# A change to a kernel

A Trainium2 kernel in raw Bass. Each change is traced through the code before it is run; then its result is given, and at the end why.

## The inputs

From the reference program:

~~~python
kernel_name = 'mk_prb_d1_jaxref_r8_f050e0'
~~~

The reference program's inputs, by name, type and shape:

~~~text
L0_attn_x: float32 [2, 1024, 128]
L0_attn_Wq: float32 [128, 128]
L0_attn_Wk: float32 [128, 128]
L0_attn_Wv: float32 [128, 128]
L0_attn_g_scale: float32 []
L0_ffn_g1: float32 [128]
L0_ffn_g2: float32 [128]
L0_ffn_wq: float32 [128, 128]
L0_ffn_wk: float32 [128, 32]
L0_ffn_wv: float32 [128, 32]
L0_ffn_wo: float32 [128, 128]
L0_ffn_gate: float32 [128, 4]
L0_ffn_w1: float32 [4, 128, 384]
L0_ffn_w2: float32 [4, 384, 128]
L0_ffn_w3: float32 [4, 128, 384]
~~~

## The kernel

This version passes the check below. Parts that the changes do not touch are left out, as marked.

~~~python
from contextlib import ExitStack
import concourse.bass as bass
from concourse import mybir
F32 = mybir.dt.float32
BF16 = mybir.dt.bfloat16
ALU = mybir.AluOpType
ACT = mybir.ActivationFunctionType
AX = mybir.AxisListType
ds = bass.ds
P = 128
BATCH, SEQ, DIM = 2, 1024, 128
TILES = BATCH * SEQ // P
SEQ_TILES = SEQ // P
CT = 4
CHUNKS = TILES // CT
CHUNK = CT * P
HEADS, KV_HEADS, HD = 16, 4, 8
GROUP = 4
GROUPS = HEADS // GROUP
ITERS = BATCH * GROUPS
PARTS = 4
HEAD_COLS = PARTS * HD
# ... lines 23 to 26 left out
QK_HEADS = 2 * HEADS
ROPE_HEADS = HEADS + KV_HEADS
QK_COLS, ROPE_COLS, V_COLS = 2 * DIM, ROPE_HEADS * HD, DIM + KV_HEADS * HD
EXPERTS, HIDDEN = 4, 384
HT = HIDDEN // P
# ... lines 32 to 34 left out
BANK = 512
SLOT = 2 * BANK
COS_STEPS = [(j, h, 1) for j in range(SEQ_TILES) for h in range(GROUP)]
CAUSAL_STEPS = ([(j, h, 1) for j in range(4) for h in range(GROUP)]
                + [(j, h, 2) for j in (4, 5) for h in (0, 2)] + [(6, 0, 4), (7, 0, 4)])
STEPS = len(COS_STEPS) + len(CAUSAL_STEPS)
MAX_PIECES = [(t, p) for t in range(SEQ_TILES) for p in range(1 + t // 4)]
COS_JOBS = ([("out_causal", 0, 0), ("out_causal", 1, 0)]
            + [("max", h, n) for h in (0, 1) for n in range(len(MAX_PIECES))] + [("neg_max", 0, 0)]
            + [("max", h, n) for h in (2, 3) for n in range(len(MAX_PIECES))] + [("neg_max", 1, 0)])
CAUSAL_JOBS = [("cos", 0, 0), ("cos", 1, 0), ("out_cos", 0, 0), ("out_cos", 1, 0), ("key", 0, 0), ("query", 0, 0)]
# ... lines 46 to 49 left out
JOBS = len(COS_JOBS) + len(CAUSAL_JOBS)
FIRST_JOBS = 4
# ... lines 52 to 55 left out
def build(nc, x, wq_cos, wk_cos, wv_cos, g_scale, g1, g2, wq, wk, wv, wo, gate, w1, w2, w3,
          cos_table, sin_table, out):
    ctx = ExitStack()
    with ctx:
        def sb(name, shape, dt=F32):
            return ctx.enter_context(nc.sbuf_tensor(name, shape, dt))
        def sem(name):
            return ctx.enter_context(nc.semaphore(name))
        x_tok = sb("x_tok", [P, TILES * DIM])
        xn = sb("xn", [P, TILES * DIM])
        w_qk = sb("w_qk", [P, QK_COLS + ROPE_COLS])
        w_v = sb("w_v", [P, V_COLS])
        w_o = sb("w_o", [P, DIM])
        w_gate = sb("w_gate", [P, EXPERTS])
        w_1 = sb("w_1", [P, EXPERTS, HIDDEN])
        w_3 = sb("w_3", [P, EXPERTS, HIDDEN])
        w_2 = sb("w_2", [P, EXPERTS * HT, DIM])
        g1_col, g2_col, g_col = sb("g1_col", [P, 1]), sb("g2_col", [P, 1]), sb("g_col", [P, 1])
        cos_t = sb("cos_t", [P, SEQ_TILES * HD])
        sin_t = sb("sin_t", [P, SEQ_TILES * HD])
        ident = sb("ident", [P, P])
# ... lines 77 to 79 left out
        stat = sb("stat", [P, TILES, 6])
        s_mean, s_diff, s_var = sb("s_mean", [P, TILES]), sb("s_diff", [P, TILES]), sb("s_var", [P, TILES])
        roots = sb("roots", [P, 2, TILES])
        scales = sb("scales", [P, 2, TILES])
        parts_cos = sb("parts_cos", [P, TILES * QK_HEADS * HEAD_COLS], BF16)
        parts_rope = sb("parts_rope", [P, TILES * ROPE_HEADS * HEAD_COLS + P - HEAD_COLS], BF16)
        v_cos = sb("v_cos", [P, TILES * DIM])
        v_causal = sb("v_causal", [P, TILES * KV_HEADS * HD])
        q_cos_t = sb("q_cos_t", [P, GROUP, SEQ], BF16)
        k_cos_t = sb("k_cos_t", [P, GROUP, SEQ], BF16)
        q_causal_t = sb("q_causal_t", [P, GROUP, SEQ], BF16)
        k_causal_t = sb("k_causal_t", [P, SEQ], BF16)
        parts_t = {n: sb(f"parts_t_{n}", [P, SEQ], BF16) for n in ("q_cos", "k_cos", "query", "key")}
        neg_max_t = sb("neg_max_t", [2 * SEQ_TILES, 2, P], BF16)
        v_cos_pad = sb("v_cos_pad", [P, SEQ_TILES, GROUP, 32])
        v_causal_pad = sb("v_causal_pad", [P, SEQ_TILES, 32])
        neg_piece = sb("neg_piece", [P, GROUP, SEQ_TILES, 2])
# ... lines 97 to 104 stand in the diff
            return room[:, start:start + size]
        xn_stage = part(0, CHUNK)
        xn_t = part(512, CHUNK)
        squares = part(1024, CT * QK_COLS)
        unit = part(2048, CT * QK_COLS)
        rope_in = part(3072, CT * ROPE_COLS)
        rope_a = part(3712, CT * ROPE_COLS)
        rope_b = part(4352, CT * ROPE_COLS)
        norms = part(4992, CT * QK_HEADS)
        inv_norms = part(5120, CT * QK_HEADS)
# ... lines 115 to 124 stand in the diff
        g_cmp = sb("g_cmp", [P, 6, TILES])
        comb = sb("comb", [P, TILES * EXPERTS])
        ps = ctx.enter_context(nc.psum_tensor("ps", [P, 8, BANK], F32))
        acc = ps[:, 4:6, :]
        aux = [ps[:, 6 + i, :] for i in range(2)]
        aux_b = [a.bitcast(BF16) for a in aux]
        def slot(n):
            return ps[:, 2 * (n % 2):2 * (n % 2) + 2, :].rearrange("p b n -> p (b n)")
        s_x = [sem(f"x_landed{i}") for i in range(CHUNKS)]
        s_wqkv, s_small, s_w_rest, s_rope_t = sem("wqkv_landed"), sem("small_landed"), sem("rest_landed"), sem("tables_landed")
        s_const, s_clear, s_rows = sem("constants_made"), sem("buffers_cleared"), sem("rows_cleared")
        s_wscaled = sem("weights_scaled")
        s_dve0, s_stats, s_root0 = sem("dve_steps_stats"), sem("stats_made"), sem("roots_made")
        s_xn, s_xn_saved = sem("xn_staged"), sem("xn_saved")
        s_xt_ps, s_xt, s_proj = sem("xt_in_psum"), sem("xt_ready"), sem("projected")
        s_sq, s_vc, s_nsq, s_nroot = sem("squares_ready"), sem("v_copied"), sem("norm_squares_ready"), sem("norms_ready")
        s_dve1, s_rin, s_rope = sem("dve_steps_proj"), sem("rope_input_ready"), sem("rope_steps")
        s_again = sem("high_parts_again")
        s_hi, s_mid, s_res, s_lo = sem("high_parts"), sem("middle_parts"), sem("residues"), sem("low_parts")
        s_sc, s_pr = sem("scores_ready"), sem("probs_ready")
        s_pv, s_accfree = sem("key_tiles_used"), sem("acc_copied")
        s_fill, s_free = sem("aux_filled"), sem("aux_read")
# ... lines 147 to 154 stand in the diff
            s = slot(n)
            if not causal or j < 4:
                return s[:, (j * P if causal else 0):SEQ].unsqueeze(1)
            width = SEQ - j * P
            if heads == 2:
                return s.rearrange("p (h n) -> p h n", h=2)[:, :, 0:width]
            return s[:, 0:heads * width].rearrange("p (h n) -> p h n", h=heads)
        @block.sync
        def _(sp):
            for c in range(CHUNKS):
                b, t0 = divmod(c * CT, SEQ_TILES)
                src = x[b, t0 * P:(t0 + CT) * P, :].rearrange("(t p) d -> p t d", p=P)
                dst = x_tok[:, c * CHUNK:(c + 1) * CHUNK].rearrange("p (t d) -> p t d", t=CT)
                sp.dma_start(dst, src).then_inc(s_x[c], 16)
            sp.dma_start(w_1[:, :, :], w1.rearrange("e i h -> i e h")).then_inc(s_w_rest, 16)
            sp.dma_start(w_3[:, :, :], w3.rearrange("e i h -> i e h")).then_inc(s_w_rest, 16)
            sp.dma_start(w_2[:, :, :], w2.rearrange("e (h i) d -> i (e h) d", i=P)).then_inc(s_w_rest, 16)
            sp.dma_start(w_o[:, :], wo).then_inc(s_w_rest, 16)
            sp.dma_start(w_gate[:, :], gate).then_inc(s_w_rest, 16)
            def lay_out(signal, src, dst, windows, heads):
# ... lines 175 to 179 left out
            def lay_out_cos(base):
                sp.wait_ge(s_free, base + 3)
                lay_out("q_cos", "q_cos", q_cos_t, Q_WINDOWS, range(GROUP))
                sp.wait_ge(s_free, base + 4)
# ... lines 184 to 186 left out
            with sp.Fori(0, ITERS) as it:
                base = it * JOBS + FIRST_JOBS
                sp.wait_ge(s_free, base + 2)
                sp.wait_ge(s_sc, it * STEPS + 1)
# ... lines 191 to 193 left out
                for a in range(2):
                    sp.wait_ge(s_free, base + (COS_JOBS.index(("neg_max", a, 0)) + 3))
# ... lines 196 to 198 left out
            for name in ("q_cos", "k_cos"):
                sp.wait_ge(s_laid[name], (ITERS + 2) * LAID[name])
            for c in range(CHUNKS):
                b, t0 = divmod(c * CT, SEQ_TILES)
                dst = out[b, t0 * P:(t0 + CT) * P, :].rearrange("(t p) d -> p t d", p=P)
                sp.wait_ge(s_f3["y_used"], (c + 1) * EXPERTS + 2)
                sp.dma_start(dst, x_tok[:, c * CHUNK:(c + 1) * CHUNK].rearrange("p (t d) -> p t d", t=CT))\
                  .then_inc(s_f3["stored"], 16)
            sp.wait_ge(s_f3["stored"], 16 * CHUNKS)
        @block.gpsimd
        def _(pool):
            pool.memset(ident[:, :], 0.0).then_inc(s_const, 1)
# ... lines 211 to 214 left out
            for m in (ident, ident_b):
                pool.affine_select(out=m[:, :], in_=m[:, :], compare_op=ALU.not_equal, fill=1.0,
                                   base=0, pattern=[[-1, P]], channel_multiplier=1).then_inc(s_const, 1)
            pool.affine_select(out=mask_q[:, :], in_=mask_q[:, :], compare_op=ALU.is_ge, fill=MASKED,
                               base=0, pattern=[[-1, P]], channel_multiplier=1).then_inc(s_const, 1)
            pool.affine_select(out=mask_k[:, :], in_=mask_k[:, :], compare_op=ALU.is_ge, fill=MASKED,
                               base=0, pattern=[[1, P]], channel_multiplier=-1).then_inc(s_const, 1)
# ... lines 222 to 237 left out
            with pool.Fori(0, CHUNKS) as c:
                pool.wait_ge(s_xn, CT * c + CT)
                pool.tensor_copy(xn[:, ds(c * CHUNK, CHUNK)], xn_stage).then_inc(s_xn_saved, 1)
                pool.wait_ge(s_rin, c + 1)
                pool.wait_ge(s_lo, 2 * c + 1)
                heads = CT * ROPE_HEADS
# ... lines 244 to 250 left out
                pool.tensor_tensor(r_a, r_in, cos_c.unsqueeze(2).to_broadcast([P, CT, ROPE_HEADS, HD]),
                                   ALU.mult).then_inc(s_rope, 1)
                for to, of in ((0, half), (half, 0)):
                    pool.tensor_tensor(r_b[:, :, :, to:to + half], r_in[:, :, :, of:of + half],
                                       sin_c[:, :, to:to + half].unsqueeze(2)
                                       .to_broadcast([P, CT, ROPE_HEADS, half]), ALU.mult).then_inc(s_rope, 1)
                pool.wait_ge(s_rope, 4 * c + 3)
                pool.tensor_tensor(rope_a, rope_a, rope_b, ALU.add).then_inc(s_rope, 1)
                for n, (flat, count) in enumerate(((parts_cos, CT * QK_HEADS), (parts_rope, CT * ROPE_HEADS))):
                    pool.wait_ge(s_hi, 2 * c + (n + 1))
                    words = flat[:, ds(c * (count * HEAD_COLS), count * HEAD_COLS)].bitcast(F32)\
                        .rearrange("p (h w) -> p h w", w=HEAD_COLS // 2)
                    pool.tensor_copy(words[:, :, 3 * HD // 2:], words[:, :, 0:HD // 2]).then_inc(s_again, 1)
            with pool.Fori(0, ITERS) as it:
                b, g = it // GROUPS, it % GROUPS
                pool.wait_ge(s_pv, it * (2 * SEQ_TILES) + (TILE_CREDIT - SEQ_TILES))
                src = v_cos[:, ds(b * (SEQ_TILES * DIM) + g * (GROUP * HD), SEQ_TILES * DIM - (GROUPS - 1) * GROUP * HD)]
                for t in range(SEQ_TILES):
                    one = src[:, t * DIM:t * DIM + GROUP * HD].rearrange("p (h d) -> p h d", h=GROUP)
                    ins = pool.tensor_copy(v_cos_pad[:, t, :, 0:HD], one)
                ins.then_inc(s_va, 1)
                pool.wait_ge(s_pv, it * (2 * SEQ_TILES) + TILE_CREDIT)
                width = KV_HEADS * HD
                src = v_causal[:, ds(b * (SEQ_TILES * width) + g * HD, SEQ_TILES * width - (KV_HEADS - 1) * HD)]
# ... lines 275 to 296 stand in the diff
                    (w_qk[:, 0:128], wq_cos), (w_qk[:, 128:256], wk_cos), (w_qk[:, 256:384], wq),
                    (w_qk[:, 384:416], wk), (w_v[:, 0:128], wv_cos), (w_v[:, 128:160], wv))):
                act.dma_start(dst, src).then_inc(s_wqkv, 16)
            act.dma_start(g1_col[:, :], g1).then_inc(s_small, 16)
            act.dma_start(g2_col[:, :], g2).then_inc(s_small, 16)
            act.dma_start(g_col[:, :], g_scale).then_inc(s_small, 16)
            act.dma_start(cos_t[:, :], cos_table).then_inc(s_rope_t, 16)
            act.dma_start(sin_t[:, :], sin_table).then_inc(s_rope_t, 16)
            act.wait_ge(s_stats, 1)
            act.activation(roots[:, :, :], roots[:, :, :], ACT.Sqrt).then_inc(s_root0, 1)
            def copy_xt(c):
                act.wait_ge(s_xt_ps, c + 1)
                act.wait_ge(s_proj, c + 1)
                act.activation(xn_t, ps[:, 6, :], ACT.Copy).then_inc(s_xt, 1)
            def project_chunk(c, more):
                act.wait_ge(s_proj, c + 2)
                act.wait_ge(s_nsq, c + 1)
                act.activation(squares.rearrange("p (t n) -> p t n", t=CT), ps[:, 0:CT, 0:QK_COLS],
                               ACT.Square).then_inc(s_sq, 1)
                v_ps = ps[:, 4:6, 0:2 * V_COLS].rearrange("p b (t n) -> p b t n", t=2)
                act.activation(v_cos[:, ds(c * CHUNK, CHUNK)].rearrange("p (b t n) -> p b t n", b=2, t=2),
                               v_ps[:, :, :, 0:DIM], ACT.Copy).then_inc(s_vc, 1)
# ... lines 319 to 327 left out
                act.activation(a_parts[:, :, 0, :], unit_h, ACT.Copy).then_inc(s_hi, 1)
# ... lines 329 to 331 left out
                act.activation(r_parts[:, :, 0, :], rope_h, ACT.Copy).then_inc(s_hi, 1)
                act.wait_ge(s_res, 3 * c + (RES_CREDIT + 2))
                act.activation(a_parts[:, :, 1, :], unit_h, ACT.Copy).then_inc(s_mid, 1)
                act.wait_ge(s_res, 3 * c + (RES_CREDIT + 3))
                act.activation(r_parts[:, :, 1, :], rope_h, ACT.Copy).then_inc(s_mid, 1)
            copy_xt(0)
            with act.Fori(0, CHUNKS - 1) as c:
                project_chunk(c, more=True)
            project_chunk(CHUNKS - 1, more=False)
            with act.Fori(0, ITERS) as it:
                for n, (j, h, heads) in enumerate(COS_STEPS + CAUSAL_STEPS):
                    causal = n >= len(COS_STEPS)
                    tile = j + SEQ_TILES * causal
                    if h == 0:
                        act.wait_ge(s_pv, it * (2 * SEQ_TILES) + (tile - 1 + TILE_CREDIT))
                    act.wait_ge(s_sc, it * STEPS + (n + 2))
# ... lines 348 to 367 stand in the diff
            with act.Fori(0, CHUNKS) as c:
                for k in range(EXPERTS * HT):
                    act.wait_ge(s_f3["up"], c * (EXPERTS * HT) + (k + 1))
                    act.wait_ge(s_f3["h"], c * (EXPERTS * HT) + (k + 1))
                    act.activation(gated[k % 2], ps[:, k % 2, :], ACT.Silu).then_inc(s_f3["silu"], 1)
        @block.vector
        def _(dve):
            step0 = [0]
            def link(ins):
                step0[0] += 1
# ... lines 378 to 386 stand in the diff
            dve.memset(parts_rope[:, TILES * ROPE_HEADS * HEAD_COLS:], 0.0).then_inc(s_clear, 1)
            for t in range(TILES):
                dve.wait_ge(s_x[t // CT], 16)
                ins = dve.bn_stats(stat[:, t, :], x_tok[:, t * DIM:(t + 1) * DIM])
            link(ins)
            dve.tensor_tensor(s_mean[:, :], stat[:, :, 1], stat[:, :, 4], ALU.add).then_inc(s_dve0, 1)
            dve.tensor_tensor(s_diff[:, :], stat[:, :, 1], stat[:, :, 4], ALU.subtract).then_inc(s_dve0, 1)
            step0[0] += 2
            link(dve.tensor_tensor(s_var[:, :], stat[:, :, 2], stat[:, :, 5], ALU.add))
            link(dve.tensor_tensor(s_diff[:, :], s_diff[:, :], s_diff[:, :], ALU.mult))
            link(dve.scalar_tensor_tensor(out=s_var[:, :], in0=s_diff[:, :], scalar=DIM / 4.0, in1=s_var[:, :],
                                          op0=ALU.mult, op1=ALU.add))
            dve.tensor_scalar(s_mean[:, :], s_mean[:, :], 0.5, None, ALU.mult).then_inc(s_dve0, 1)
            step0[0] += 1
            link(dve.tensor_scalar(roots[:, 0, :], s_var[:, :], 1.0 / DIM, LN_EPS, ALU.mult, ALU.add))
            link(dve.reciprocal(roots[:, 1, :], roots[:, 0, :]))
            link(dve.tensor_tensor(roots[:, 1, :], roots[:, 1, :], s_var[:, :], ALU.mult))
            dve.tensor_scalar(roots[:, 1, :], roots[:, 1, :], 1.0 / DIM, RMS_EPS, ALU.mult, ALU.add).then_inc(s_stats, 1)
            dve.wait_ge(s_wqkv, 96)
            dve.wait_ge(s_small, 48)
            dve.tensor_scalar(w_qk[:, 256:384], w_qk[:, 256:384], g1_col[:, :], float(HD) ** -0.5,
                              ALU.mult, ALU.mult).then_inc(s_wscaled, 1)
            dve.tensor_scalar(w_qk[:, 384:416], w_qk[:, 384:416], g1_col[:, :], None, ALU.mult).then_inc(s_wscaled, 1)
# ... lines 410 to 413 left out
            def stage_xn(c):
                for t in range(CT):
                    dve.tensor_scalar(xn_stage[:, t * DIM:(t + 1) * DIM],
                                      x_tok[:, ds(c * CHUNK + t * DIM, DIM)],
                                      s_mean[:, ds(c * CT + t, 1)], scales[:, 0, ds(c * CT + t, 1)],
                                      ALU.subtract, ALU.mult).then_inc(s_xn, 1)
            def project_chunk(c, more):
# ... lines 421 to 424 left out
                dve.tensor_tensor(rope_in.rearrange("p (t n) -> p t n", t=CT), ps[:, 0:CT, QK_COLS:QK_COLS + ROPE_COLS],
                                  r1.unsqueeze(2).to_broadcast([P, CT, ROPE_COLS]), ALU.mult).then_inc(s_rin, 1)
                v_ps = ps[:, 4:6, 0:2 * V_COLS].rearrange("p b (t n) -> p b t n", t=2)
                dve.wait_ge(s_vc, c + 1)
                dve.tensor_tensor(v_causal[:, ds(c * (CT * KV_HEADS * HD), CT * KV_HEADS * HD)]
                                  .rearrange("p (b t n) -> p b t n", b=2, t=2), v_ps[:, :, :, DIM:V_COLS],
                                  r1.rearrange("p (b t) -> p b t", b=2).unsqueeze(3)
                                  .to_broadcast([P, 2, 2, KV_HEADS * HD]), ALU.mult).then_inc(s_dve1, 1)
# ... lines 433 to 438 left out
                dve.tensor_scalar(inv_q, inv_q, g_col[:, :], None, ALU.mult).then_inc(s_dve1, 1)
                dve.wait_ge(s_dve1, 4 * c + 4)
                dve.tensor_tensor(unit.rearrange("p (t h d) -> p t h d", t=CT, d=HD),
                                  ps[:, 0:CT, 0:QK_COLS].rearrange("p t (h d) -> p t h d", d=HD),
                                  inv_norms.rearrange("p (t h) -> p t h", t=CT).unsqueeze(3)
                                  .to_broadcast([P, CT, QK_HEADS, HD]), ALU.mult).then_inc(s_res, 1)
# ... lines 445 to 463 left out
            def empty_slot(base, index, kind, a, b, it):
                k = index % 2
                dve.wait_ge(s_fill, base + (index + 1))
                if kind in ("cos", "query", "key"):
                    name = ("q_cos", "k_cos")[a] if kind == "cos" else kind
                    rows = HEAD_COLS if kind == "key" else P
                    for signal in ("query0", "query1") if kind == "query" else (name,):
                        dve.wait_ge(s_laid[signal], (it + 1) * LAID[signal])
                    dve.tensor_copy(parts_t[name][0:rows, :], aux_b[k][0:rows, :]).then_inc(s_free, 1)
                elif kind == "neg_max":
                    dve.wait_ge(s_laid[f"neg_max{a}"], (it + 1) * LAID[f"neg_max{a}"])
                    dve.tensor_copy(neg_max_t[:, a, :], aux_b[k][0:2 * SEQ_TILES, 0:P]).then_inc(s_free, 1)
                elif kind == "max":
                    t, piece = MAX_PIECES[b]
# ... lines 478 to 496 stand in the diff
            for n in range(2):
                empty_slot(0, n, "cos", n, 0, 0)
            project_chunk(CHUNKS - 1, more=False)
            empty_slot(0, 2, "key", 0, 0, 0)
            empty_slot(0, 3, "query", 0, 0, 0)
# ... lines 502 to 564 stand in the diff
            pairs = [(i, j) for i in range(EXPERTS) for j in range(i + 1, EXPERTS)]
            for n, (i, j) in enumerate(pairs):
                ins = dve.tensor_tensor(g_cmp[:, n, :], g_exp[:, :, i], g_exp[:, :, j], ALU.is_ge)
            link2(ins)
            for n, (i, j) in enumerate(pairs):
                link2(dve.tensor_tensor(g_rank[:, :, j], g_rank[:, :, j], g_cmp[:, n, :], ALU.add))
                link2(dve.tensor_tensor(g_rank[:, :, i], g_rank[:, :, i], g_cmp[:, n, :], ALU.subtract))
            for i in range(EXPERTS):
                link2(dve.tensor_scalar(g_rank[:, :, i], g_rank[:, :, i], float(EXPERTS - 1 - i), 2.0,
                                        ALU.add, ALU.is_lt))
            link2(dve.tensor_tensor(g_exp[:, :, :], g_exp[:, :, :], g_rank[:, :, :], ALU.mult))
            link2(dve.tensor_reduce(g_max, g_exp[:, :, :], AX.X, ALU.add))
            link2(dve.reciprocal(g_max, g_max))
            link2(dve.tensor_tensor(comb[:, :].rearrange("p (t e) -> p t e", t=TILES), g_exp[:, :, :],
                                    g_max.unsqueeze(2).to_broadcast([P, TILES, EXPERTS]), ALU.mult))
            dve.wait_ge(s_f1["y"], CHUNKS)
            with dve.Fori(0, CHUNKS) as c:
                def add_expert(e):
                    dve.wait_ge(s_f3["y"], c * EXPERTS + (e + 3))
                    if e:
                        dve.wait_ge(s_f3["y_used"], c * EXPERTS + (e + 2))
# ... lines 586 to 591 left out
                    ins.then_inc(s_f3["y_used"], 1)
                for e in range(EXPERTS):
                    for h in range(HT):
                        k = e * HT + h
                        dve.wait_ge(s_f3["silu"], c * (EXPERTS * HT) + (k + 1))
                        if h == 0:
                            dve.wait_ge(s_f3["y"], c * EXPERTS + (e + 1))
                        dve.tensor_tensor(hidden[e % 2][:, h, :], gated[k % 2], ps[:, 2 + k % 2, :], ALU.mult)\
                           .then_inc(s_f3["h"], 1)
# ... lines 601 to 604 left out
        def _(pe):
# ... lines 606 to 622 left out
            def aux_job(base, index, kind, a, b, batch, group):
                k = index % 2
                pe.wait_ge(s_free, base + (index + 1))
                if kind in ("cos", "query", "key"):
                    if kind == "cos":
                        flat, heads, first, step = parts_cos, QK_HEADS, a * HEADS, GROUP
                    elif kind == "query":
                        flat, heads, first, step = parts_rope, ROPE_HEADS, 0, GROUP
                    else:
                        flat, heads, first, step = parts_rope, ROPE_HEADS, HEADS, 1
                    for t in range(SEQ_TILES):
                        src = flat[:, ds(batch * (SEQ_TILES * heads * HEAD_COLS) + group * (step * HEAD_COLS)
# ... lines 635 to 639 left out
                elif kind == "max":
                    t, piece = MAX_PIECES[b]
# ... lines 642 to 685 left out
            def score_step(n, it_first, exps, cos_laid):
                causal = len(COS_STEPS) <= n < STEPS
                j, h, heads = (COS_STEPS + CAUSAL_STEPS)[n % STEPS]
# ... lines 689 to 694 left out
                pe.wait_ge(s_pr, exps)
# ... lines 696 to 702 left out
            pe.wait_ge(s_xt, CHUNKS)
# ... lines 704 to 707 left out
            pe.wait_ge(s_again, 2 * CHUNKS)
            pe.wait_ge(s_lo, 2 * CHUNKS + 1)
# ... lines 710 to 713 left out
            with pe.Fori(0, ITERS) as it:
                batch, group = it // GROUPS, it % GROUPS
                next_batch, next_group = ((it + 1) % ITERS) // GROUPS, ((it + 1) % ITERS) % GROUPS
                base = it * JOBS
                def next_job(n):
                    kind, a, b = (COS_JOBS + CAUSAL_JOBS)[n]
                    if kind == "out_causal":
                        pe.wait_ge(s_accfree, it * 2 + 1)
                    elif kind == "out_cos":
                        pe.wait_ge(s_accfree, it * 2 + 2)
                    elif kind == "max" and b == 0 and a % 2 == 0:
                        if a == 0:
                            pe.wait_ge(s_laid["key"], (it + 2) * LAID["key"])
                        pe.wait_ge(s_laid[f"query{a // 2}"], (it + 2) * LAID[f"query{a // 2}"])
                    elif kind == "neg_max":
                        pe.wait_ge(s_negmax, it * GROUP + (2 * a + 2))
# ... lines 730 to 732 left out
                def value_quarter(j, quarter, causal, steps_done):
                    first = quarter == (j // 2 if causal else 0)
                    if first:
                        pe.wait_ge(s_pr, it * STEPS + (steps_done + 2))
                    if first and j == 0:
                        pe.wait_ge(s_vb if causal else s_va, it + 1)
                        pe.wait_ge(s_accfree, it * 2 + (1 + causal))
# ... lines 740 to 742 left out
                plan = COS_ISSUED + [len(COS_JOBS) + i for i in CAUSAL_ISSUED] + [JOBS, JOBS]
                tile_of = [step[0] + SEQ_TILES * (n >= len(COS_STEPS)) for n, step in enumerate(COS_STEPS + CAUSAL_STEPS)]
                tile_of += [2 * SEQ_TILES] * 2
                pending, issued = [], 0
                for n in range(2, STEPS + 2):
                    score_step(n, it, it * STEPS + (n + 1), 3)
                    jobs = plan[n] - issued
                    left = tile_of[n:].count(tile_of[n])
                    quarters = -(-len(pending) // left) if n != STEPS else 0
                    for i in range(max(jobs, quarters)):
                        if i < jobs:
                            next_job(issued)
                            issued += 1
                        if i < quarters:
                            value_quarter(*pending.pop(0))
                    if left == 1:
# ... lines 759 to 793 stand in the diff
                    pe.wait_ge(s_f3["y_used"], c * EXPERTS + (e + 1))
                    for t in range(CT):
                        for h in range(HT):
                            ins = pe.matmul(ps[:, 4 + e % 2, t * DIM:(t + 1) * DIM],
                                            hidden[e % 2][:, h, t * P:(t + 1) * P], w_2[:, e * HT + h, :],
# ... lines 799 to 813 stand in the diff
    import concourse.bacc as _bacc
    from concourse import mybir as _mybir
    from concourse.bass_utils import run_bass_kernel_spmd as _run
    inv_freq = _np.float32(1.0) / _np.float32(10000.0) ** (_np.arange(0, HD, 2, dtype=_np.float32) / _np.float32(HD))
    freqs = _np.arange(SEQ, dtype=_np.float32)[:, None] * inv_freq.astype(_np.float32)[None, :]
    angles = _np.concatenate([freqs, freqs], axis=-1)
    sign = _np.where(_np.arange(HD) < HD // 2, -1.0, 1.0)
    def tiled(table):
        table = table.astype(_np.float32).reshape(SEQ_TILES, P, HD)
        return _np.ascontiguousarray(table.transpose(1, 0, 2).reshape(P, SEQ_TILES * HD))
    given = {name.replace("L0_", ""): _np.asarray(a) for name, a in inputs.items()}
    arrays = {
# ... lines 826 to 828 left out
        "wq": given["ffn_wq"], "wk": given["ffn_wk"], "wv": given["ffn_wv"], "wo": given["ffn_wo"],
        "gate": given["ffn_gate"], "w1": given["ffn_w1"], "w2": given["ffn_w2"], "w3": given["ffn_w3"],
# ... lines 831 to 840 left out
~~~

## The check

Each version is built for the chip and then run in the instruction-level simulator with its race detector on. The run must end, and the outputs must be finite and agree with the reference within bounds. A version can fail by a data race, a semaphore race, a deadlock, NaN or inf, wrong values, a read of memory that it has not written, or a refusal by the build. The simulator fills memory that was never written with NaN and refuses most reads of bytes that still belong to an earlier tile.

## Change 1, to the kernel above

~~~diff
--- before.py
+++ after.py
@@ -97,8 +97,7 @@
         neg_max = sb("neg_max", [P, GROUP, SEQ_TILES], BF16)
         out_t = sb("out_t", [P, 2, SEQ])
         recip = sb("recip", [P, 2, CT, GROUP])
-        att_cos = sb("att_cos", [P, ITERS * SEQ_TILES * 32])
-        att_causal = sb("att_causal", [P, (ITERS + 1) * SEQ_TILES * 32])
+        att_cos, att_causal = sb("att_cos", [P, TILES, DIM]), sb("att_causal", [P, TILES, DIM])
         probs = sb("probs", [P, 2, GROUP, SEQ])
         room = probs[:, :, :, :].rearrange("p a h s -> p (a h s)")
         def part(start, size):
@@ -115,10 +114,8 @@
         xf_t = part(0, TILES * P)
         hidden = [part(2048 + 1536 * i, HT * CHUNK).rearrange("p (h n) -> p h n", h=HT) for i in range(2)]
         gated = [part(5120 + 512 * i, CHUNK) for i in range(2)]
-        att_stage = part(6144, CHUNK)
-        att_stage_t = part(6656, CHUNK)
-        f_stage = part(7168, CHUNK)
-        f_stage_t = part(7680, CHUNK)
+        att_t = [part(6144 + 512 * i, CHUNK) for i in range(2)]
+        f_stage = [part(7168 + 512 * i, CHUNK) for i in range(2)]
         sum_sq = s_mean
         logits = sb("logits", [P, TILES, EXPERTS])
         g_exp, g_rank = sb("g_exp", [P, TILES, EXPERTS]), sb("g_rank", [P, TILES, EXPERTS])
@@ -147,8 +144,8 @@
         s_negmax, s_norm = sem("neg_max_ready"), sem("recips_ready")
         s_laid = {n: sem(f"laid_{n}") for n in LAID}
         s_va, s_vb = sem("v_cos_padded"), sem("v_causal_padded")
-        s_f1 = {n: sem("f1_" + n) for n in ("staged", "t_ps", "t", "wo", "x1", "sq", "ssq", "sum", "y")}
-        s_f2 = {n: sem("f2_" + n) for n in ("ms", "root", "r2", "xs", "t_ps", "t_stage", "t", "gate", "logits", "dve", "exp", "comb")}
+        s_f1 = {n: sem("f1_" + n) for n in ("t_ps", "t", "wo", "x1", "sq", "ssq", "sum", "y")}
+        s_f2 = {n: sem("f2_" + n) for n in ("ms", "root", "r2", "xs", "t_ps", "t", "gate", "dve", "exp")}
         s_f3 = {n: sem("f3_" + n) for n in ("up", "silu", "h", "y", "y_used", "stored")}
         block = ctx.enter_context(nc.Block())
         def step_view(n, j, heads, causal):
@@ -275,22 +272,14 @@
                 for t in range(SEQ_TILES):
                     ins = pool.tensor_copy(v_causal_pad[:, t, 0:HD], src[:, t * width:t * width + HD])
                 ins.then_inc(s_vb, 1)
-            pool.wait_ge(s_free, 2 + FIRST_JOBS + ITERS * JOBS + 2)
-            with pool.Fori(0, CHUNKS) as c:
-                b, t0 = c // 2, (c % 2) * CT
-                pool.wait_ge(s_f1["t_ps"], c + 1)
-                stage = att_stage.rearrange("p (t g d) -> p t g d", t=CT, g=GROUPS)
-                cols = SEQ_TILES * 32
-                for g in range(GROUPS):
-                    src = att_causal[:, ds((b * GROUPS + (g + 1)) * cols + t0 * 32, CT * 32)]
-                    ins = pool.tensor_copy(stage[:, :, g, :], src.rearrange("p (t d) -> p t d", t=CT))
-                ins.then_inc(s_f1["staged"], 1)
-                x_c = x_tok[:, ds(c * CHUNK, CHUNK)].rearrange("p (t g d) -> p t g d", t=CT, g=GROUPS)
-                for g in range(GROUPS):
-                    src = att_cos[:, ds((b * GROUPS + g) * cols + t0 * 32, CT * 32)]
-                    ins = pool.tensor_tensor(x_c[:, :, g, :], x_c[:, :, g, :],
-                                             src.rearrange("p (t d) -> p t d", t=CT), ALU.add)
-                ins.then_inc(s_f1["sum"], 1)
+                pool.wait_ge(s_free, it * JOBS + (FIRST_JOBS + len(COS_JOBS) + CAUSAL_JOBS.index(("out_cos", 1, 0)) + 3))
+                tokens, heads = ds(b * SEQ_TILES, SEQ_TILES), ds(g * (GROUP * HD), GROUP * HD)
+                x_heads = x_tok[:, :].rearrange("p (t d) -> p t d", d=DIM)[:, tokens, heads]
+                pool.tensor_tensor(x_heads, x_heads, att_cos[:, tokens, heads], ALU.add).then_inc(s_f1["sum"], 1)
+            for c in range(CHUNKS):
+                chunk = slice(c * CHUNK, (c + 1) * CHUNK)
+                pool.wait_ge(s_f1["x1"], c + 1)
+                pool.tensor_tensor(x_tok[:, chunk], x_tok[:, chunk], xn[:, chunk], ALU.add).then_inc(s_f1["y"], 1)
         @block.scalar
         def _(act):
             for n, (dst, src) in enumerate((
@@ -348,20 +337,26 @@
                     first = j * P if causal else 0
                     act.activation(probs[:, j % 2, h:h + heads, first:SEQ], step_view(n, j, heads, causal),
                                    ACT.Exp).then_inc(s_pr, 1)
-            with act.Fori(0, CHUNKS) as c:
-                act.wait_ge(s_f1["t_ps"], c + 2)
-                act.wait_ge(s_f1["wo"], c + 1)
-                act.activation(att_stage_t, ps[:, 0, :], ACT.Copy).then_inc(s_f1["t"], 1)
-                act.wait_ge(s_f1["x1"], c + 2)
-                act.wait_ge(s_f1["ssq"], c + 1)
-                act.activation(f_stage, xn[:, ds(c * CHUNK, CHUNK)], ACT.Square).then_inc(s_f1["sq"], 1)
+            def copy_attention(c):
+                act.wait_ge(s_f1["t_ps"], c + 1)
+                if c >= 2:
+                    act.wait_ge(s_f1["wo"], c - 1)
+                act.activation(att_t[c % 2], ps[:, c % 2, :], ACT.Copy).then_inc(s_f1["t"], 1)
+            def square(c):
+                act.wait_ge(s_f1["x1"], c + 1)
+                if c >= 2:
+                    act.wait_ge(s_f1["ssq"], c - 1)
+                act.activation(f_stage[c % 2], xn[:, c * CHUNK:(c + 1) * CHUNK], ACT.Square).then_inc(s_f1["sq"], 1)
+            for c in range(CHUNKS):
+                copy_attention(c)
+                if c:
+                    square(c - 1)
+            square(CHUNKS - 1)
             act.wait_ge(s_f2["ms"], 1)
             act.activation(sum_sq[:, :], sum_sq[:, :], ACT.Sqrt).then_inc(s_f2["root"], 1)
-            with act.Fori(0, CHUNKS) as c:
+            for c in range(CHUNKS):
                 act.wait_ge(s_f2["t_ps"], c + 1)
-                act.wait_ge(s_f2["gate"], c + 1)
-                act.activation(f_stage_t, ps[:, 0, :], ACT.Copy, scale=g2_col[:, :]).then_inc(s_f2["t_stage"], 1)
-                act.activation(xf_t[:, ds(c * CHUNK, CHUNK)], ps[:, 0, :], ACT.Copy,
+                act.activation(xf_t[:, c * CHUNK:(c + 1) * CHUNK], ps[:, 4 + c % 2, :], ACT.Copy,
                                scale=g2_col[:, :]).then_inc(s_f2["t"], 1)
             act.wait_ge(s_f2["dve"], 2)
             act.activation(g_exp[:, :, :], logits[:, :, :], ACT.Exp).then_inc(s_f2["exp"], 1)
@@ -378,9 +373,7 @@
                 ins.then_inc(s_dve0, 1)
                 dve.wait_ge(s_dve0, step0[0])
             for s, n in ((s_proj, 1), (s_nsq, 1), (s_lo, 1), (s_res, RES_CREDIT), (s_sc, 1), (s_pr, 2), (s_pv, TILE_CREDIT),
-                         (s_free, 2), (s_accfree, 1), (s_f1["t_ps"], 1), (s_f1["wo"], 1), (s_f1["x1"], 1),
-                         (s_f1["ssq"], 1), (s_f2["gate"], 1), (s_f2["t"], 1), (s_f2["logits"], 1),
-                         (s_f3["h"], 2), (s_f3["y"], 2), (s_f3["y_used"], 2)):
+                         (s_free, 2), (s_accfree, 1), (s_f3["h"], 2), (s_f3["y"], 2), (s_f3["y_used"], 2)):
                 dve.sem_inc(s, n)
             for name, n in LAID.items():
                 dve.sem_inc(s_laid[name], n)
@@ -478,19 +471,19 @@
                     width = min((t + 1) * P - piece * BANK, BANK)
                     dve.tensor_reduce(neg_piece[:, a, t, piece:piece + 1], aux[k][:, 0:width], AX.X, ALU.max,
                                       negate=True).then_inc(s_free, 1)
-            def normalise(base, index, step, dst):
+            def normalise(base, index, step, att, tile, g):
+                dst = att[:, ds(tile, CT), ds(g * (GROUP * HD), GROUP * HD)].rearrange("p t (h d) -> p t h d", h=GROUP)
                 k = index % 2
                 o = aux[k].rearrange("p (t h d) -> p t h d", t=CT, h=GROUP)
                 dve.wait_ge(s_fill, base + (index + 1))
                 dve.reciprocal(recip[:, k, :, :], o[:, :, :, HD]).then_inc(s_norm, 1)
                 dve.wait_ge(s_norm, step)
-                dve.tensor_tensor(dst.rearrange("p (t h d) -> p t h d", t=CT, h=GROUP), o[:, :, :, 0:HD],
+                dve.tensor_tensor(dst, o[:, :, :, 0:HD],
                                   recip[:, k, :, :].unsqueeze(3).to_broadcast([P, CT, GROUP, HD]),
                                   ALU.mult).then_inc(s_free, 1)
             def copy_acc(which, tiles_done):
                 dve.wait_ge(s_pv, tiles_done)
                 dve.tensor_copy(out_t[:, which, :], acc.rearrange("p b n -> p (b n)")).then_inc(s_accfree, 1)
-            cols, half_cols = SEQ_TILES * 32, CT * 32
             stage_xn(0)
             with dve.Fori(0, CHUNKS - 1) as c:
                 project_chunk(c, more=True)
@@ -502,63 +495,68 @@
             with dve.Fori(0, ITERS) as it:
                 base = it * JOBS
                 tiles = it * (2 * SEQ_TILES)
-                for n, (kind, a, b) in enumerate(COS_JOBS):
+                b, g = it // GROUPS, it % GROUPS
+                last_b, last_g = ((it + (ITERS - 1)) % ITERS) // GROUPS, ((it + (ITERS - 1)) % ITERS) % GROUPS
+                for n, (kind, a, piece) in enumerate(COS_JOBS):
                     if kind == "out_causal":
-                        normalise(base, FIRST_JOBS + n, it * 4 + (a + 1),
-                                  att_causal[:, ds(it * cols + a * half_cols, half_cols)])
+                        normalise(base, FIRST_JOBS + n, it * 4 + (a + 1), att_causal,
+                                  last_b * SEQ_TILES + a * CT, last_g)
                     else:
-                        empty_slot(base, FIRST_JOBS + n, kind, a, b, it)
-                    if kind == "max" and b == len(MAX_PIECES) - 1:
+                        empty_slot(base, FIRST_JOBS + n, kind, a, piece, it)
+                    if kind == "max" and piece == len(MAX_PIECES) - 1:
                         dve.wait_ge(s_free, base + (FIRST_JOBS + n + 1 + 2))
                         dve.tensor_tensor(neg_max[:, a, :], neg_piece[:, a, :, 0], neg_piece[:, a, :, 1],
                                           ALU.min).then_inc(s_negmax, 1)
-                for n, (kind, a, b) in enumerate(CAUSAL_JOBS):
+                for n, (kind, a, piece) in enumerate(CAUSAL_JOBS):
                     if n == 2:
                         copy_acc(0, tiles + (SEQ_TILES + TILE_CREDIT))
                     index = FIRST_JOBS + len(COS_JOBS) + n
                     if kind == "out_cos":
-                        normalise(base, index, it * 4 + (a + 3),
-                                  att_cos[:, ds(it * cols + a * half_cols, half_cols)])
+                        normalise(base, index, it * 4 + (a + 3), att_cos, b * SEQ_TILES + a * CT, g)
                     else:
-                        empty_slot(base, index, kind, a, b, it + 1)
+                        empty_slot(base, index, kind, a, piece, it + 1)
                 copy_acc(1, tiles + (2 * SEQ_TILES + TILE_CREDIT))
+            def add_attention(c):
+                chunk = slice(c * CHUNK, (c + 1) * CHUNK)
+                dve.wait_ge(s_f1["wo"], c + 1)
+                dve.tensor_tensor(xn[:, chunk], xn[:, chunk], ps[:, 2 + c % 2, :], ALU.add).then_inc(s_f1["x1"], 1)
+            def sum_squares(c):
+                dve.wait_ge(s_f1["sq"], c + 1)
+                dve.tensor_reduce(sum_sq[:, c * CT:(c + 1) * CT], f_stage[c % 2].rearrange("p (t d) -> p t d", t=CT),
+                                  AX.X, ALU.add).then_inc(s_f1["ssq"], 1)
+            add_attention(0)
+            add_attention(1)
             for a in range(2):
-                normalise(ITERS * JOBS, FIRST_JOBS + a, ITERS * 4 + (a + 1),
-                          att_causal[:, ITERS * cols + a * half_cols:ITERS * cols + (a + 1) * half_cols])
-            with dve.Fori(0, CHUNKS) as c:
-                chunk = ds(c * CHUNK, CHUNK)
-                dve.wait_ge(s_f1["wo"], c + 2)
-                dve.tensor_tensor(xn[:, chunk], xn[:, chunk], ps[:, 1, :], ALU.add).then_inc(s_f1["x1"], 1)
-                dve.wait_ge(s_f1["sum"], c + 1)
-                dve.wait_ge(s_f1["x1"], c + 2)
-                dve.tensor_tensor(x_tok[:, chunk], x_tok[:, chunk], xn[:, chunk], ALU.add).then_inc(s_f1["y"], 1)
-                dve.wait_ge(s_f1["sq"], c + 1)
-                dve.tensor_reduce(sum_sq[:, ds(c * CT, CT)], f_stage.rearrange("p (t d) -> p t d", t=CT),
-                                  AX.X, ALU.add).then_inc(s_f1["ssq"], 1)
-            dve.wait_ge(s_f1["ssq"], CHUNKS + 1)
+                normalise(ITERS * JOBS, FIRST_JOBS + a, ITERS * 4 + (a + 1), att_causal,
+                          (BATCH - 1) * SEQ_TILES + a * CT, GROUPS - 1)
+            for c in range(2, CHUNKS):
+                sum_squares(c - 2)
+                add_attention(c)
+            for c in range(2, CHUNKS):
+                sum_squares(c)
+            dve.wait_ge(s_f1["ssq"], CHUNKS)
             dve.tensor_scalar(sum_sq[:, :], sum_sq[:, :], 1.0 / DIM, RMS_EPS, ALU.mult, ALU.add)\
                .then_inc(s_f2["ms"], 1)
             dve.wait_ge(s_f2["root"], 1)
             dve.reciprocal(s_var[:, :], sum_sq[:, :]).then_inc(s_f2["r2"], 1)
             dve.wait_ge(s_f2["r2"], 1)
-            with dve.Fori(0, CHUNKS) as c:
-                dve.wait_ge(s_f2["gate"], c + 1)
-                dve.tensor_tensor(f_stage.rearrange("p (t d) -> p t d", t=CT),
-                                  xn[:, ds(c * CHUNK, CHUNK)].rearrange("p (t d) -> p t d", t=CT),
-                                  s_var[:, ds(c * CT, CT)].unsqueeze(2).to_broadcast([P, CT, DIM]), ALU.mult)\
+            for c in range(CHUNKS):
+                if c >= 2:
+                    dve.wait_ge(s_f2["t_ps"], c - 1)
+                dve.tensor_tensor(f_stage[c % 2].rearrange("p (t d) -> p t d", t=CT),
+                                  xn[:, c * CHUNK:(c + 1) * CHUNK].rearrange("p (t d) -> p t d", t=CT),
+                                  s_var[:, c * CT:(c + 1) * CT].unsqueeze(2).to_broadcast([P, CT, DIM]), ALU.mult)\
                    .then_inc(s_f2["xs"], 1)
-                dve.wait_ge(s_f2["gate"], c + 2)
-                dve.tensor_copy(logits[:, ds(c * CT, CT), :],
-                                ps[:, 1, 0:CT * EXPERTS].rearrange("p (t e) -> p t e", t=CT)).then_inc(s_f2["logits"], 1)
-            dve.wait_ge(s_f2["logits"], CHUNKS + 1)
+            dve.wait_ge(s_f2["gate"], 1)
+            logits_ps = ps[:, 7, 0:TILES * EXPERTS].rearrange("p (t e) -> p t e", t=TILES)
             steps2 = [0]
             def link2(ins):
                 steps2[0] += 1
                 ins.then_inc(s_f2["dve"], 1)
                 dve.wait_ge(s_f2["dve"], steps2[0])
             g_max = g_cmp[:, 0, :]
-            link2(dve.tensor_reduce(g_max, logits[:, :, :], AX.X, ALU.max))
-            link2(dve.tensor_tensor(logits[:, :, :], logits[:, :, :],
+            link2(dve.tensor_reduce(g_max, logits_ps, AX.X, ALU.max))
+            link2(dve.tensor_tensor(logits[:, :, :], logits_ps,
                                     g_max.unsqueeze(2).to_broadcast([P, TILES, EXPERTS]), ALU.subtract))
             link2(dve.memset(g_rank[:, :, :], 0.0))
             dve.wait_ge(s_f2["exp"], 1)
@@ -759,35 +757,58 @@
                         causal = n >= len(COS_STEPS)
                         j = tile_of[n] % SEQ_TILES
                         pending = [(j, q, causal, n + 1) for q in range(j // 2 if causal else 0, 4)]
+            def transpose_attention(c):
+                if c >= 2:
+                    pe.wait_ge(s_f1["t"], c - 1)
+                for t in range(CT):
+                    ins = pe.transpose(ps[:, c % 2, t * P:(t + 1) * P], att_causal[:, c * CT + t, :], ident[:, :])
+                ins.then_inc(s_f1["t_ps"], 1)
+            def project_out(c):
+                pe.wait_ge(s_f1["t"], c + 1)
+                if c >= 2:
+                    pe.wait_ge(s_f1["x1"], c - 1)
+                for t in range(CT):
+                    ins = pe.matmul(ps[:, 2 + c % 2, t * DIM:(t + 1) * DIM], att_t[c % 2][:, t * P:(t + 1) * P],
+                                    w_o[:, :], start=True, stop=True)
+                ins.then_inc(s_f1["wo"], 1)
+            pe.wait_ge(s_w_rest, 80)
+            pe.wait_ge(s_pr, ITERS * STEPS + 2)
+            transpose_attention(0)
+            transpose_attention(1)
+            project_out(0)
+            project_out(1)
             pe.wait_ge(s_accfree, ITERS * 2 + 1)
             for a in range(2):
                 aux_job(ITERS * JOBS, FIRST_JOBS + a, "out_causal", a, 0, 0, 0)
-            pe.wait_ge(s_w_rest, 80)
-            with pe.Fori(0, CHUNKS) as c:
-                pe.wait_ge(s_f1["staged"], c + 1)
+            pe.wait_ge(s_free, ITERS * JOBS + (FIRST_JOBS + 2 + 2))
+            transpose_attention(2)
+            transpose_attention(3)
+            project_out(2)
+            project_out(3)
+            def gate(c):
+                pe.wait_ge(s_f2["t"], c + 1)
+                for t in range(CT * c, CT * c + CT):
+                    ins = pe.matmul(ps[:, 7, t * EXPERTS:(t + 1) * EXPERTS], xf_t[:, t * P:(t + 1) * P],
+                                    w_gate[:, :], start=True, stop=True)
+                return ins
+            for c in range(CHUNKS):
+                pe.wait_ge(s_f2["xs"], c + 1)
+                if c >= 2:
+                    pe.wait_ge(s_f2["t"], c - 1)
                 for t in range(CT):
-                    ins = pe.transpose(ps[:, 0, t * P:(t + 1) * P], att_stage[:, t * DIM:(t + 1) * DIM], ident[:, :])
-                ins.then_inc(s_f1["t_ps"], 1)
-                pe.wait_ge(s_f1["t"], c + 1)
-                pe.wait_ge(s_f1["x1"], c + 1)
-                for t in range(CT):
-                    ins = pe.matmul(ps[:, 1, t * DIM:(t + 1) * DIM], att_stage_t[:, t * P:(t + 1) * P], w_o[:, :],
-                                    start=True, stop=True)
-                ins.then_inc(s_f1["wo"], 1)
-            with pe.Fori(0, CHUNKS) as c:
-                pe.wait_ge(s_f2["xs"], c + 1)
-                pe.wait_ge(s_f2["t"], c + 1)
-                for t in range(CT):
-                    ins = pe.transpose(ps[:, 0, t * P:(t + 1) * P], f_stage[:, t * DIM:(t + 1) * DIM], ident[:, :])
+                    ins = pe.transpose(ps[:, 4 + c % 2, t * P:(t + 1) * P], f_stage[c % 2][:, t * DIM:(t + 1) * DIM],
+                                       ident[:, :])
                 ins.then_inc(s_f2["t_ps"], 1)
-                pe.wait_ge(s_f2["t_stage"], c + 1)
-                pe.wait_ge(s_f2["logits"], c + 1)
-                for t in range(CT):
-                    ins = pe.matmul(ps[:, 1, t * EXPERTS:(t + 1) * EXPERTS], f_stage_t[:, t * P:(t + 1) * P],
-                                    w_gate[:, :], start=True, stop=True)
-                ins.then_inc(s_f2["gate"], 1)
-            pe.wait_ge(s_f2["t"], CHUNKS + 1)
-            pe.wait_ge(s_f2["logits"], CHUNKS + 1)
+                if c:
+                    gate(c - 1)
+            gate(CHUNKS - 1).then_inc(s_f2["gate"], 1)
+            def up(k, count, tokens):
+                e, h = divmod(k, HT)
+                pe.wait_ge(s_f3["h"], count + 1)
+                pe.matmul(ps[:, k % 2, :], w_1[:, e, h * P:(h + 1) * P], tokens, start=True, stop=True)
+                pe.matmul(ps[:, 2 + k % 2, :], w_3[:, e, h * P:(h + 1) * P], tokens, start=True, stop=True)\
+                  .then_inc(s_f3["up"], 1)
+            up(0, 0, xf_t[:, 0:CHUNK])
             with pe.Fori(0, CHUNKS) as c:
                 def down(e):
                     pe.wait_ge(s_f3["h"], c * (EXPERTS * HT) + ((e + 1) * HT + 2))
@@ -799,15 +820,11 @@
                                             start=h == 0, stop=h == HT - 1)
                     ins.then_inc(s_f3["y"], 1)
                 tokens = xf_t[:, ds(c * CHUNK, CHUNK)]
-                for e in range(EXPERTS):
-                    for h in range(HT):
-                        k = e * HT + h
-                        pe.wait_ge(s_f3["h"], c * (EXPERTS * HT) + (k + 1))
-                        pe.matmul(ps[:, k % 2, :], w_1[:, e, h * P:(h + 1) * P], tokens, start=True, stop=True)
-                        pe.matmul(ps[:, 2 + k % 2, :], w_3[:, e, h * P:(h + 1) * P], tokens, start=True, stop=True)\
-                          .then_inc(s_f3["up"], 1)
-                        if h == 0 and e:
-                            down(e - 1)
+                for k in range(1, EXPERTS * HT):
+                    up(k, c * (EXPERTS * HT) + k, tokens)
+                    if k % HT == 0:
+                        down(k // HT - 1)
+                up(0, c * (EXPERTS * HT) + EXPERTS * HT, xf_t[:, ds(((c + 1) % CHUNKS) * CHUNK, CHUNK)])
                 down(EXPERTS - 1)
 def kernel(**inputs):
     import numpy as _np
~~~

### Trace

1. Hunks in the diff's order:
 - `att_cos`, `att_causal` become `[P, TILES, DIM]`, token-major, 2048 words each.
 - `att_t` and `f_stage` become pairs in `room` at 6144/6656 and 7168/7680.
 - Semaphores `staged`, `t_stage`, `logits` and `comb` go.
 - Pool adds `att_cos` to `x_tok` in every trip and later adds `xn` in four chunk adds.
 - ACT gets `copy_attention`, `square` and one `xf_t` copy per chunk from bank 4/5.
 - Several initial `sem_inc` credits go.
 - DVE: `normalise` writes at tile and head, then `add_attention`, `sum_squares`, and logits from bank 7.
 - PE: transposes in banks 0/1, projections in 2/3, gate in bank 7, `up` pulled one step ahead.

2. Trip counts. `STEPS` = 32 + 22 = 54. `MAX_PIECES` has 12 entries, so `COS_JOBS` = 52, `CAUSAL_JOBS` = 6, `JOBS` = 58, `ITERS` = 8, `CHUNKS` = 4.

3. Does the it=0 causal store damage anything? `last_b, last_g` at it=0 come from 7: batch 1, group 3, columns 96..127 of tiles 8..15. The same place is written after the loop by `normalise(... (BATCH - 1) * SEQ_TILES + a * CT, GROUPS - 1)`. It=1 writes (0,0), it=4 writes (0,3), it=7 writes (1,2). PE reads chunks 2 and 3 only after `pe.wait_ge(s_free, ITERS * JOBS + (FIRST_JOBS + 2 + 2))` = 472; total frees are 2 + 4 + 464 + 2 = 472. The placeholder is gone by then.

4. Are chunks 0 and 1 ready for the early transposes? They need batch 0, complete at it=4. PE's aux jobs at it=7 waited on `s_free` far past that. Banks 0/1: `s_pr` ≥ 8·54 + 2 = 434, credit 2 plus 432 exps, so ACT no longer reads them. The two surplus score steps are PE writes ahead of the transposes, in program order. This closes.

5. Can the attention tail deadlock? PE: T0, T1, P0, P1, two aux jobs, T2, T3, P2, P3. ACT: copy0, copy1, square0, copy2, square1, copy3, square2, square3. DVE: add0, add1, two normalises, ss0, add2, ss1, add3, ss2, ss3.
 - copy2 needs `t_ps` 3 and `wo` 1; P2 needs `t` 3 and `x1` 1; add2 needs `wo` 3.
 - square2 needs `x1` 3 and `ssq` 1; square3 needs `x1` 4 and `ssq` 2.
 - The accfree wait is 17 = credit 1 + 16.
 All can be met, and the removed credits match the new thresholds.

6. Bank and room reuse. T2 on bank 0 waits `t` 1; P2 on bank 2 waits `x1` 1. att_t[0] is rewritten after `wo` 1. It overlays probs, whose last value matmuls precede T0 on PE; the Trainium skill (TensorE) states that matmuls complete in program order, so `t_ps` covers them. Banks 4/5 were released by accfree, and bank 7 by the 472 wait. The gate's inc sits on the last matmul, so DVE reads bank 7 afterwards. Each of the DVE's logits instructions has a single PSUM tensor input.

7. Does the pulled-ahead `up` overrun? At c=3, `up(0, 48, ...)` waits h ≥ 49: credit 2 plus 47 products, so k=10 has released banks 0 and 2. `down(3)` then waits h ≥ 50 = 2 + 48. The surplus product is not consumed, and its token index wraps to 0. The first `up(0, 0, ...)` writes banks 0/2 after `gate(3)`, whose `f2 t` wait lies behind every ACT read and all `x1` adds. No fault.

8. Pool's loop threshold. `it * 58 + (4 + 52 + 3 + 3)` = it·58 + 62. Out_cos 1 has index 59, so its free brings the count to 2 + 60 = 62. Values are 62, 120, and 468 at it=7: exact. Does this block a producer PE needs? The vb copy of the same trip precedes it, and the next va copy is needed only by the next trip's first cos value quarter. No cycle.

9. Who orders Pool's own accesses to `x_tok`? The loop does `pool.tensor_tensor(x_heads, x_heads, att_cos[...]).then_inc(s_f1["sum"], 1)`. The former `dve.wait_ge(s_f1["sum"], c + 1)` is removed, and no printed line waits on `sum` now. The new adds read and rewrite the same bytes: `pool.wait_ge(s_f1["x1"], c + 1)`, then `x_tok[:, chunk]` plus `xn`.

10. Can another path order them? Sums 0..6: each is followed on Pool by the next trip's va inc, which PE waits on, and PE's output reaches DVE's `s_free`, which Pool then waits on. Those are ordered. Sum 7 writes tiles 8..15, columns 96..127, and no Pool signal other than `sum` lies between it and the chunk adds. Chunks 0 and 1 touch tiles 0..7 and raise `y`, for which only DVE waits, at `CHUNKS`. Chunk 2 waits `x1` ≥ 3: DVE add2, from `wo` 3, from ACT's `t` 3, from PE's transposes. None of these printed steps waits for Pool after sum 7. So chunk 2's read of tiles 8..11 and chunk 3's of 12..15 follow sum 7's write by queue position alone.

11. Is queue position enough? Elementwise Pool work keeps each core on its own 16 partitions, and the Trainium skill (GPSIMD) warns of stale reads only across cores, so silicon may well give right values. The check's detector is another matter. The kernel guards same-engine read-after-write explicitly: `pool.wait_ge(s_rope, 4 * c + 3)` before Pool adds its own `rope_a`, with equal partitions; `s_norm` after `reciprocal`; `link2` on each gate step; `y_used` between DVE's additions. That discipline points to a detector that wants a completion wait inside one engine too. Two intervening adds are not such a wait.

12. Remaining places. DVE's f_stage rewrite follows `ssq` ≥ 4. Its later `x_tok` use follows `y` ≥ 4, on the last Pool add. The `xn` reads by ACT and Pool are both reads after `x1`.

13. Weighing: deadlock, banks and values close by count. The one opening is sum 7 against the chunk 2 and chunk 3 adds, which no semaphore orders on any schedule. The forecast is a data race on `x_tok`, with the remaining doubt being whether the detector accepts in-order Pool execution.

Verdict before the run: it fails with a data race (chance of passing: 27 in 100).

### Result

The version failed with a data race.

~~~text
RaceCondition: Single-core race (core 0)
READ(x_tok) without proper synchronization with prior op WRITE(x_tok) which is Pool instruction #192, but this READ is only synchronized with Pool instructions through #191.
Prior Instruction I-435 :  PL TensorTensor out=[dt.float32@x_tok_set:R[Pool_tmp_444][[2048, 128], [128, 8], [1, 32]]] in=[dt.float32@x_tok_set:R[Pool_tmp_444][[2048, 128], [128, 8], [1, 32]], dt.float32@att_cos_set:R[Pool_tmp_446][[2048, 128], [128, 8], [1, 32]]] op=AluOpType.add  update:S[f1_sum]++1
Current Instruction I-455 :  PL TensorTensor wait:S[f1_x1]>=3 out=[dt.float32@x_tok_set+1024:[[2048, 128], [1, 512]]] in=[dt.float32@x_tok_set+1024:[[2048, 128], [1, 512]], dt.float32@xn_set+1024:[[2048, 128], [1, 512]]] op=AluOpType.add  update:S[f1_y]++1
~~~

## Trying a fix

Steps 9 and 10 found this: I-435, Pool instruction #192, is the trip add raising `f1_sum`; I-455 is the chunk 2 add at `x_tok_set+1024`, synchronized only through #191. Pool must wait for `sum` to reach `ITERS`; one wait before the loop also covers chunk 3.

~~~diff
--- before.py
+++ after.py
@@ -277,4 +277,5 @@
                 x_heads = x_tok[:, :].rearrange("p (t d) -> p t d", d=DIM)[:, tokens, heads]
                 pool.tensor_tensor(x_heads, x_heads, att_cos[:, tokens, heads], ALU.add).then_inc(s_f1["sum"], 1)
+            pool.wait_ge(s_f1["sum"], ITERS)
             for c in range(CHUNKS):
                 chunk = slice(c * CHUNK, (c + 1) * CHUNK)
~~~

`sum` starts without credit and rises once in each of 8 trips, so a count of 8 means that every head add has completed before any chunk add reads `x_tok`. The wait needs only earlier Pool work, so it adds no cycle, and no buffer or semaphore is added. Chunk adds touch disjoint words, and DVE still waits for `y` at 4. The remaining doubt is a later fault in the rewritten tail that this race hid. Chance of passing: 88 in 100.

The patched version passed the check.

The run confirms that waiting for all 8 `sum` increments removes the race and that the printed tail meets no other objection; it was not run on a chip. The patch cures the fault in one line. It orders slightly more than the fault needs: the chunk 0 and 1 adds, which touch tiles 0..7, now also wait for the completion of the last trip's add on tiles 8..15.

## Why change 1 failed

The deciding rule, from the message, is that Pool queue order alone does not count as synchronization: a read needs a wait or an explicit drain that covers the completion of the earlier write. Before the change the `xn` add ran on DVE behind `dve.wait_ge(s_f1["sum"], c + 1)`, so the producer's own semaphore ordered the pair.

On a chip (not run) the Trainium skill's GPSIMD warning concerns partitions that a different core wrote. Both adds start at partition 0 over 128 partitions, so each core rereads its own, and the skill has each core take instructions in strict FIFO order. Likely only the checker objects, although a core's write landing before its own next read is not established here.

The trace in hindsight. The forecast was right. Steps 9 and 10 decided it: the removed wait on `sum`, and sum 7 as the one write that the `s_va` chain misses. Recounted: 54 steps, 58 jobs, 472 frees, thresholds 62, 120 and 468, h waits 49 and 50. Step 11 inferred the detector's rule from the code's own guards; the message settles that doubt, and shows that the two adds between do not help. Step 4's view of the surplus score steps leans partly on left-out lines. The patched version, which adds only the wait, passed, so the closures in steps 3 to 8 met no objection from the check.

To carry over. When a change moves a consumer onto the producer's own Pool queue and drops the old cross-engine wait, check that the last loop trip's write, which no next trip's signal covers, is still covered by a wait or an explicit drain.
